# A change to a kernel

A Trainium2 kernel in raw Bass. Each change is traced through the code before it is run; then its result is given, and at the end why.

## The inputs

From the reference program:

~~~python
kernel_name = 'mk_gnn_preln_d4_gnn_r8_c9e156'
~~~

The reference program's inputs, by name, type and shape:

~~~text
x: float32 [6250, 64]
src: int32 [206250]
dst: int32 [206250]
edge_attr_8: float32 [206250, 8]
edge_type_16: int32 [206250]
edge_weight: float32 [206250]
L0_gnn_basis_msg_wt: float32 [64, 64, 16]
L0_gnn_basis_msg_bias: float32 [64, 16]
L0_gnn_basis_self_wt: float32 [64, 64, 16]
L0_gnn_basis_self_bias: float32 [64, 16]
L0_gnn_lin_comb: float32 [1, 16]
L1_gnn_weight: float32 [16, 64, 64]
L3_gnn_W_src: float32 [64, 64]
L3_gnn_b_src: float32 [64]
L3_gnn_W_tgt: float32 [64, 64]
L3_gnn_b_tgt: float32 [64]
L3_gnn_W_edge: float32 [64, 8]
L3_gnn_b_edge: float32 [64]
L3_gnn_W1: float32 [64, 192]
L3_gnn_b1: float32 [64]
L3_gnn_W2: float32 [32, 64]
L3_gnn_b2: float32 [32]
L3_gnn_W3: float32 [1, 32]
L3_gnn_b3: float32 [1]
~~~

## The kernel

This version passes the check below. Parts that the changes do not touch are left out, as marked.

~~~python
from contextlib import ExitStack
import concourse.bass as bass
from concourse import mybir
F32 = mybir.dt.float32
I32 = mybir.dt.int32
I16 = mybir.dt.int16
BF16 = mybir.dt.bfloat16
ALU = mybir.AluOpType
ACT = mybir.ActivationFunctionType
AX = mybir.AxisListType
P = 128
LN_EPS = 1e-5
L2_EPS = 1e-12
NEG_SLOPE = 0.01
G = 8
R = 4
def gnn_kernel(nc, x, src, dst, edge_attr, etype, eweight, msg_wt, msg_b, self_wt, self_b, lin, rel_w,
               W_src, b_src, W_tgt, b_tgt, W_edge, b_edge, W1, b1, W2, b2, W3, b3, out):
    N, D = x.shape
    E = src.shape[0]
    EA = edge_attr.shape[1]
    NREL = rel_w.shape[0]
    NBASE = msg_wt.shape[2]
    H2 = W2.shape[0]
    NODE_BLOCKS = -(-N // P)
    BG = 4
    NJ = -(-NODE_BLOCKS // BG)
    NB = NJ * BG
    NP = NB * P
    TILES = -(-E // P)
    assert NJ % 2 == 1 and NJ >= 5
    NC = -(-(TILES + NODE_BLOCKS - 1) // P)
    STEPS = NC * P
    assert STEPS % (G * R) == 0 and D == 64 and G * EA == 64 and H2 == 32
    NG = STEPS // G
    PAD_DST = NODE_BLOCKS * P - 1
    assert PAD_DST >= N
    DA = D + 1
    NH = 3
# ... lines 40 to 48 stand in the diff
    COLS = KP * KC
    assert COLS == NODE_BLOCKS * P and KC <= P and P % 2 == 0
    NCH = -(-(TILES + PAD_DST + 1) // P)
    ITER = NC * P // (G * R)
    SUBS = P // G
    PER_TURN = (3, 2)
# ... lines 55 to 58 left out
    BUILD_ITERS = tuple(k * SUBS // (R * t) for k, t in zip(CHUNKS, PER_TURN))
    assert all(i * R * t == k * SUBS and i <= ITER for i, k, t in zip(BUILD_ITERS, CHUNKS, PER_TURN)) and NCH <= KP
    assert all(b * R * t % (2 * SUBS) == 0 for b, t in zip(BODY, PER_TURN)) and min(BUILD_ITERS) > max(BODY)
    QS = SUBS // R
# ... lines 63 to 69 stand in the diff
            return ctx.enter_context(nc.sbuf_tensor(name, shape, dt))
        def sem(name):
            return ctx.enter_context(nc.semaphore(name))
        def dram(name, shape, dt=F32):
# ... lines 74 to 79 stand in the diff
        tab1 = dram("tab1", (NP, NREL * D))
        rec2_d = dram("rec2_d", (STEPS, RW2))
        B_d = dram("B_d", (NCH * P * COLS,))
        emb_d = dram("emb_d", (NP, D))
        tab3 = dram("tab3", (NP, 2 * D))
        X = sb("X", [P, NB * D])
        H = sb("H", [P, NB * DA])
        pair = sb("pair", [P, 2, NB * D])
        TMP = pair[:, 0, :]
        AG = pair[:, 1, :]
        Xv = X[:].rearrange("p (b f) -> p b f", f=D)
        Hv = H[:].rearrange("p (b f) -> p b f", f=DA)[:, :, 0:D]
# ... lines 92 to 101 left out
        blkR = sb("blkR", [1, STEPS], I32)
# ... lines 103 to 105 left out
        def part(words):
            used[0] += words
            assert used[0] <= BUFS * COLS
            return arena[:, used[0] - words:used[0]]
# ... lines 110 to 121 left out
        t3_0 = used[0] - pc_flat.shape[1] - STEPS
        assert t3_words <= STEPS + pc_flat.shape[1]
        T3 = arena[:, t3_0:t3_0 + t3_words].bitcast(BF16).rearrange("p (x f) -> p x f", x=3)
        tb = TO[:, R * G * P // 2:R * G * P // 2 + 3 * G * D].bitcast(BF16).rearrange("p (h k x f) -> p h k x f", h=2, k=G, x=3)
        Lw = pc_flat[:, 0:2 * G * KP].rearrange("p (h s k) -> p h s k", h=2, s=G)
# ... lines 127 to 141 stand in the diff
        tcolAll = sb("tcolAll", [P, KP], I32)
        tcol2 = sb("tcol2", [P, 2], I32)
        dcolAll = sb("dcolAll", [P, NCH])
        dcur = sb("dcur", [P, 1])
        dvI = sb("dvI", [P, NCH], I32)
# ... lines 147 to 151 left out
        s2i = sb("s2i", [P, 2, NC], I32)
        s2f = sb("s2f", [P, 2, NC])
# ... lines 154 to 159 stand in the diff
        iotaP = sb("iotaP", [P, 1])
        iotaPi = sb("iotaPi", [P, 1], I32)
        ident = sb("ident", [P, P])
        stepN = sb("stepN", [P, NC])
# ... lines 164 to 170 stand in the diff
        be = sb("be", [D, 1])
# ... lines 172 to 187 left out
        rec1f = rec1F.rearrange("p (c j) -> p c j", j=RW1)
        rec1i = rec1F.bitcast(I32).rearrange("p (c j) -> p c j", j=RW1)
        rec2f = arena[:, ST0:ST0 + NC * RW2].rearrange("p (c j) -> p c j", j=RW2)
        src_raw = pc_flat[:, 0:STEPS].bitcast(I32).rearrange("p (c j) -> p c j", j=P)
        rec_buf = (gat[:, 0:2, :].rearrange("p r f -> p (r f)"), S_flat)
# ... lines 193 to 195 left out
        edgeB = sb("edgeB", [P, 2, NC], I32)
        start = sb("start", [P, NC])
        tot = sb("tot", [P, 2])
        tile_i = sb("tile_i", [P, NC], I32)
# ... lines 200 to 217 stand in the diff
            acc_done rows_ps pass_ok out_in
# ... lines 219 to 223 left out
        b_in = [sem(f"b_in{u}") for u in range(BUFS)]
# ... lines 225 to 228 left out
        def has_nodes(j, b):
            return not isinstance(j, int) or j * BG + b < NODE_BLOCKS
        def blocks_done(j, b):
            return BG - b if not has_nodes(j, b + 1) else 1
        stair_g = [sem(f"stair_g{h}") for h in range(2)]
        stair_o = [sem(f"stair_o{h}") for h in range(2)]
        attr_o = [sem(f"attr_o{h}") for h in range(2)]
        block = ctx.enter_context(nc.Block())
        s_ = sems
        FULL = E // STEPS
        REST = E - FULL * STEPS
        NFULL = N // P
        NREST = N - NFULL * P
        TF = E // P
# ... lines 243 to 253 stand in the diff
        def wait(eng, semaphore, value):
            if not isinstance(value, int) or value > 0:
                eng.wait_ge(semaphore, value)
        def turns(eng, n, body):
# ... lines 258 to 261 left out
        def message_turns(n, eng, body):
            size, turn = BODY[n], PER_TURN[n]
            per_body = size * R * turn // SUBS
            def parts(b, k):
                at = [[(k * R + r) * turn + t for t in range(turn)] for r in range(R)]
# ... lines 267 to 274 left out
            if BUILD_ITERS[n] < ITER:
                none = [[] for r in range(R)]
                with eng.Fori(BUILD_ITERS[n], ITER - 1) as i:
                    body(i, none)
                body(ITER - 1, none)
        def next_chunk(row, pos):
            for c, at, h in row:
# ... lines 282 to 295 stand in the diff
                for h in range(2):
                    body(i * 2 + (h + 1), 1 - h)
            body(NC - 2, 1)
            body(NC - 1, 0)
# ... lines 300 to 306 stand in the diff
            sp.wait_ge(s_["zero_ok"], 2)
            load_edges(sp, src_raw, src, s_["edges_in"])
            for half, (wt, bias) in enumerate(((msg_wt, msg_b), (self_wt, self_b))):
                wv = srcT if half == 0 else rowT
# ... lines 311 to 318 stand in the diff
                         (Ae[:], W_edge), (be[:], col(b_edge)), (W1n[:], W1),
                         (W2n[0:H2, 0:D], W2), (W2n[H2:2 * H2, D:P], W2),
                         (W3n[0:1, 0:H2], W3), (W3n[1:2, H2:2 * H2], W3), (W3n[2:3, 2 * H2:3 * H2], W3), (W3n[3:4, 3 * H2:4 * H2], W3),
                         (b1r[:, 0:D], b1.rearrange("(u f) -> u f", u=1)), (b1r[:, D:P], b1.rearrange("(u f) -> u f", u=1)), (b2c[0:H2, :], col(b2)), (b2c[H2:2 * H2, :], col(b2)),
# ... lines 323 to 329 stand in the diff
            sp.dma_start(attrs[TF:TF + 1, 0:EREST], flat[TF * P * EA:E * EA].rearrange("(u j) -> u j", u=1)).then_inc(s_["rec_out"], 16)
# ... lines 331 to 339 stand in the diff
                def group(j):
                    for h in range(2):
                        sp.wait_ge(s_["proj_mv"], (n * NJ + j) * BG + (h + 1) * hb)
                        if not isinstance(j, int):
                            sp.sem_inc(s_["turns_begun"], 1)
                        sp.dma_start(tab.rearrange("(p b) f -> p b f", p=P)[:, bass.ds(j * BG + h * hb, hb), :],
                                     (stage0 if n == 0 else TO)[:, h * hb * width:(h + 1) * hb * width].rearrange("p (b f) -> p b f", f=width)).then_inc(tab_out[h], 16)
                turns(sp, NJ, group)
            tables(0, tab0, D)
# ... lines 349 to 359 stand in the diff
                sp.dma_start(Web[k * EA:(k + 1) * EA, k, :], We[:]).then_inc(s_["web_in"], 16)
            sp.dma_start(Web[2 * EA:2 * EA + 1, :, :], b1w[:].rearrange("p (t f) -> p t f", t=2)).then_inc(s_["web_in"], 16)
            def matrix_out(n):
                def quarters(c):
                    for r in range(R):
                        sp.wait_ge(s_["bev"], c * SUBS + (r + 1) * QS)
                        if not isinstance(c, int):
                            sp.sem_inc(s_["turns_begun"], 1)
                        rows = P // R * COLS
                        sp.dma_start(B_d[bass.ds(c * (P * COLS) + r * rows, rows)].rearrange("(i q x) -> q i x", q=P, x=KC),
                                     stg[:, r % 2, :].rearrange("p (i x) -> p i x", x=KC)).then_inc(b_out[r % 2], 16)
# ... lines 371 to 375 left out
            for h in range(2):
                sp.wait_ge(tab_out[h], 32 * NJ)
                sp.wait_ge(b_out[h], NCH * 2 * 16)
            sp.wait_ge(s_["l1_done"], 1)
# ... lines 380 to 385 stand in the diff
            sp.wait_ge(s_["proj_mv"], 3 * NJ * BG)
            def edge_rows(i):
                for r in range(R):
                    g = i * R + r
                    wait(sp, s_["ST_ok"], g - R + 1)
# ... lines 391 to 394 left out
                    wait(sp, s_["pre_ps"], g - R + 1)
                    sp.dma_start(attrT[0:2 * EA, r, :].rearrange("p (q e) -> p q e", e=P), attr_s[bass.ds(g, 1), :, :, :].rearrange("g q m e -> m (g q) e")).then_inc(attr_in[r], 16)
            for h in range(2):
                sp.wait_ge(tab_out[h], 48 * NJ)
# ... lines 399 to 466 left out
        def _(act):
            parts = [0]
# ... lines 469 to 478 left out
            act.dma_start(Xv[:, 0:NFULL, :], x[0:NFULL * P, :].rearrange("(b p) f -> p b f", p=P)).then_inc(s_["x_in"], 16)
            act.dma_start(Xv[0:NREST, NFULL, :], x[NFULL * P:N, :]).then_inc(s_["x_in"], 16)
            load_edges(act, rec2f[:, :, 3 * P:4 * P], eweight, s_["weights_in"])
            act.wait_ge(s_["tiles_ok"], 1)
            act.dma_start(start_d.rearrange("(p c) -> p c", c=NC), start[:]).then_inc(s_["start_out"], 16)
            act.wait_ge(s_["start_out"], 16)
            act.dma_start(startB, start_d.rearrange("(u s) -> u s", u=1).to_broadcast([P, STEPS])).then_inc(s_["start_in"], 16)
            std(0, LN_SPLIT)
            act.wait_ge(s_["mlp_T"], 1)
            act.copy(W1t[:], ps[0][0:D, 0:4 * D]).then_inc(s_["mlp_Tc"], 1)
            act.copy(W2t[:], ps[1][:, 0:2 * H2])
            act.copy(W3t[:], ps[1][:, P:P + 4]).then_inc(s_["mlp_Tc"], 2)
            act.wait_ge(s_["mlp_mm"], 1)
            act.wait_ge(s_["zero_ok"], 6)
            act.copy(W4[:], ps[2][0:DA, 0:4 * D]).then_inc(s_["mlp_c"], 1)
            act.copy(b1w[:], ps[3][0:1, P:2 * P]).then_inc(s_["mlp_c"], 1)
            act.copy(We[:], ps[3][0:EA, D:2 * D]).then_inc(s_["mlp_c"], 1)
# ... lines 496 to 529 stand in the diff
                    cols = bass.ds(j * (BG * D) + 2 * u * D, 2 * D)
                    tw = width // 2
                    act.copy((stage0 if n == 0 else TO)[:, 2 * u * tw:2 * (u + 1) * tw].rearrange("p (b f) -> p b f", b=2), two[:, :, 0:tw])
# ... lines 533 to 537 left out
                    ins.then_inc(s_["proj_mv"], 2)
# ... lines 539 to 541 left out
                width = (2 * D, NREL * D, 4 * D)[n]
                act.wait_ge(s_["ln_ok"], ln_parts - 1)
# ... lines 544 to 558 left out
                act.wait_ge(s_["ln_ok"], ln_parts)
# ... lines 560 to 571 left out
                stationary(NJ - 1, 0)
                move(NJ - 2)
# ... lines 574 to 580 stand in the diff
                r, j = pos // QS, pos % QS
                if j == 0:
# ... lines 583 to 596 stand in the diff
                    act.copy(idx[:, r, :], table[:, r * G:(r + 1) * G]).then_inc(s_["idx_ok"], 1)
                def groups(i, parts):
                    for r in range(R):
# ... lines 600 to 609 stand in the diff
                            columns_of(*ahead)
                message_turns(n, act, groups)
            def iota_bank():
                act.copy(ps[0][:, 0:P], iotaN[:]).then_inc(s_["iota_ok"], 1)
# ... lines 614 to 616 left out
            def attributes(c, h):
# ... lines 618 to 624 stand in the diff
            columns_of(0, 0)
# ... lines 626 to 631 left out
            iota_bank()
# ... lines 633 to 640 stand in the diff
                    act.copy(ET[0:rows, k * 512:k * 512 + n], ps[k][0:rows, 0:n]).then_inc(s_["ev_a"], 1)
                act.wait_ge(s_["sum_ok"], m + 1)
                for q in range(0, 7, 2):
                    act.wait_ge(s_["hop_T"], m * 7 + q + 1)
                    if q < 6:
                        act.copy(AGh[:, 4 * q:4 * q + 4, :, :], ps[(q - 1) % 8][:].rearrange("p (b h f) -> p b h f", b=4, h=2)).then_inc(s_["ag_a"], 1)
                    else:
                        act.copy(AG[:, 4 * q * D:(4 * q + 1) * D], ps[(q - 1) % 8][:, 0:D]).then_inc(s_["ag_a"], 1)
            std(0, LN_SPLIT)
            turn(2, 7)
            for r in range(R):
                act.wait_ge(s_["mm_ok"], EDGE * NG + r + 1)
                act.copy(idx[:, r, :], srcT[:, r * G:(r + 1) * G]).then_inc(s_["idx_ok"], 1)
            act.copy(ps[5][:, 0:P], iotaN[:]).then_inc(s_["iota_ok"], 1)
            regs = [act.alloc_register(f"act_blk{k}") for k in range(G)]
            for h in range(2):
                act.wait_ge(tab_out[h], 48 * NJ)
# ... lines 658 to 691 left out
        def _(pe):
# ... lines 693 to 706 left out
            pe.transpose(ps[2][0:DA, 2 * D:3 * D], At[:], ident[0:D, 0:D]).then_inc(s_["mlp_T"], 1)
# ... lines 708 to 712 left out
            pe.matmul(ps[3][0:EA, D:2 * D], Ae[:], W1t[:, 2 * D:3 * D], start=True, stop=True).then_inc(s_["mlp_mm"], 1)
            pe.wait_ge(s_["off_in"], 1)
            pe.matmul(ps[6][0:KP, 0:1], lower[0:KP, 0:KP], begs[:, 0, P - 1:P], start=True, stop=True).then_inc(s_["off_ps"], 1)
            pe.wait_ge(s_["tile_in"], 1)
            pe.transpose(ps[5][:, 0:KP], begs[:, 1, :], ident[0:KP, 0:KP]).then_inc(s_["tile_ps"], 1)
            def project(n, w, width, k):
# ... lines 719 to 758 stand in the diff
                    products(j, j)
                with pe.Fori(1, (NJ - 1) // 2) as i:
# ... lines 761 to 764 left out
            def record_columns(c, h):
                pe.wait_ge(s_["wm_ok"], c + 1)
                wait(pe, s_["cols_ok"], c)
                for f in range(3):
# ... lines 769 to 776 stand in the diff
                    ins = pe.matmul(ps[3 + j % 2][a * KP:(a + 1) * KP, i2 * KC:(i2 + 1) * KC], Lw[:, j % 2, t, :], Rc[:, j % 2, t, :],
                                    start=True, stop=True)
                ins.then_inc(s_["bmm"], 1)
# ... lines 780 to 785 stand in the diff
                        for k in range(G):
# ... lines 787 to 794 stand in the diff
                message_turns(n, pe, groups)
            pe.wait_ge(s_["mlp_c"], 3)
            pe.wait_ge(s_["w0_ok"], 1)
            project(0, W0, 2 * D, DA)
            pe.wait_ge(s_["proj_mv"], NJ * BG)
            pe.wait_ge(s_["tix_ok"], 2)
# ... lines 801 to 814 stand in the diff
            segment(1)
            for m in range(NH):
                for c in range(NCH):
                    u = m * NCH + c
                    pe.wait_ge(b_in[u % BUFS], (u // BUFS + 1) * 16)
# ... lines 820 to 901 left out
        def _(dve):
# ... lines 903 to 907 left out
            dve.memset(rec1i[:, :, P:2 * P], PAD_DST).then_inc(s_["zero_ok"], 1)
            dve.memset(src_raw, 0).then_inc(s_["zero_ok"], 1)
            dve.memset(rec1i[:, :, 2 * P:3 * P], 0).then_inc(s_["zero_ok"], 1)
# ... lines 911 to 917 stand in the diff
            dve.memset(zeroP[:], 0.0)
            dve.memset(H[:].rearrange("p (b f) -> p b f", f=DA)[:, :, D:DA], 1.0).then_inc(s_["zero_ok"], 1)
# ... lines 920 to 923 left out
            chain(dve.tensor_copy(stepN[:], tile_i[:]))
            dve.tensor_tensor(twoI[:], ident[:, 0:D], ident[:, D:P], ALU.add)
# ... lines 926 to 932 stand in the diff
            chain(dve.tensor_copy(blo[:], edgeB[:, 0, :]))
            chain(dve.tensor_copy(cnt[:], edgeB[:, 1, :]))
            chain(dve.scalar_tensor_tensor(cnt[:], cnt[:], 1.0, blo[:], ALU.add, ALU.subtract))
            chain(dve.scalar_tensor_tensor(cnt2[:], df[:, :, P - 1], 1.0, df[:, :, 0], ALU.add, ALU.subtract))
            dve.tensor_reduce(tot[:, 1:2], cnt2[:], AX.X, ALU.add)
            chain(dve.tensor_reduce(tot[:, 0:1], cnt[:], AX.X, ALU.add))
            dve.sem_inc(s_["base_mm"], 1)
# ... lines 940 to 955 left out
            dve.sem_inc(s_["tiles_ok"], 1)
# ... lines 957 to 964 left out
            parts = [0]
# ... lines 966 to 976 left out
                dve.sem_inc(s_["ln_var"], 1)
# ... lines 978 to 980 left out
                dve.sem_inc(s_["ln_ok"], 1)
# ... lines 982 to 984 left out
            dve.tensor_tensor_scan(begs[:, 0, :], ps[7][0:KP, P:2 * P], zeroP[:], 0.0, ALU.add, ALU.add).then_inc(s_["off_in"], 1)
# ... lines 986 to 993 left out
            dve.wait_ge(s_["off_ps"], 1)
            chain(dve.tensor_copy(offs[:], ps[6][0:KP, 0:1]))
            dve.tensor_scalar(begs[:, 1, :], begs[:, 0, :], offs[:, 0:1], -1.0, ALU.add, ALU.add).then_inc(s_["tile_in"], 1)
# ... lines 997 to 1006 left out
            for c in range(NC):
                last = dve.tensor_scalar(tile_i[:, c:c + 1], cnt[:, c:c + 1], float(first[c] - 1), None, ALU.add)
            chain(last)
# ... lines 1010 to 1024 stand in the diff
                dve.wait_ge(s_["stair_d"], c * 3 + 2)
                dve.tensor_scalar(fld16[h], fld[:, P:2 * P], nblk[:, 0:1], None, ALU.add)
                dve.tensor_scalar(fld[:, P:2 * P], fld[:, P:2 * P], nblk[:, 0:1], None, ALU.add).then_inc(s_["stair_f"], 1)
                dve.wait_ge(s_["stair_T"], c + 1)
# ... lines 1029 to 1035 stand in the diff
                dve.wait_ge(s_["stair_d"], c * 3 + 3)
            tiles_of(0, 0)
            tiles_of(1, 1)
            dve.wait_ge(s_["tile_ps"], 1)
            chain(dve.tensor_copy(tcolAll[:], ps[5][:, 0:KP]))
            chain(dve.tensor_copy(tcol2[:], tcolAll[:, 0:2]))
            dve.sem_inc(s_["tix_ok"], 2)
            dve.wait_ge(s_["rec2_out"], 16)
            column_turns(dve, columns)
            dve.sem_inc(s_["stair_done"], 1)
            def steps_of(t, g, width=P):
                return t[:, bass.ds(g * G, G)].rearrange("p (k u) -> p k u", u=1).to_broadcast([P, G, width])
            def iota_view(n, w):
                bank = ps[5] if n == EDGE else ps[0]
                return bank[:, 0:w].rearrange("p (u n) -> p u n", u=1).to_broadcast([P, G, w])
            def one_hot(n, g, h):
                wait(dve, s_["mm_ok"], n * NG + g + (R - 1))
                dve.tensor_tensor(S[:, h, :, :], steps_of(relT, g), iota_view(n, P), ALU.is_equal).then_inc(s_["S_ok"], 1)
            regs = [dve.alloc_register(f"dve_blk{k}") for k in range(G)]
            def accumulate(n, i, r, acc):
                dve.reg_load(regs, blkR[0:1, bass.ds(i * (R * G) + r * G, G)])
                cols = [dve.snap(x_, min_val=0, max_val=(NODE_BLOCKS - 1) * D) for x_ in regs]
                dve.wait_ge(s_["mm_ok"], i * R + (n * NG + r + R + 1))
                for k in range(G):
                    if not (isinstance(i, int) and n == 0 and (i * R + r) * G + k < 2):
                        dve.wait_ge(s_["acc_ok"], i * (R * G) + ((n * NG + r) * G + k - 1))
                    a = (acc, TMP)[k % 2][:, bass.ds(cols[k], D)]
                    dve.tensor_tensor(a, a, ps[6 + r % 2][:, k * D:(k + 1) * D], ALU.add).then_inc(s_["acc_ok"], 1)
            def record_weights(c, h):
                dve.wait_ge(rec_g[h], (c + (2 - h)) * 8)
                dve.tensor_tensor(dcur[:], recb[:, h, RW2 - 1:RW2], stepV[:, bass.ds(c, 1)], ALU.add).then_inc(s_["row_d"], 1)
                dve.wait_ge(s_["row_d"], c + 1)
                dve.scalar_tensor_tensor(recb[:, h, 3 * P:4 * P], recb[:, h, 2 * P:3 * P], dcur[:, 0:1], recb[:, h, 3 * P:4 * P],
# ... lines 1069 to 1075 stand in the diff
                if j == 0:
                    dve.wait_ge(s_["cols_ok"], c + 1)
# ... lines 1078 to 1087 stand in the diff
                dve.tensor_tensor(Lw[:, j % 2, :, :], ohp, column(2, KP), ALU.mult).then_inc(s_["lhs_ok"], 1)
            def message_pass(n, acc):
                chain(dve.memset(TMP[:], 0.0))
                dve.wait_ge(s_["iota_ok"], n + 1)
                one_hot(n, 0, 0)
                def groups(i, parts):
                    for r in range(R):
# ... lines 1095 to 1102 stand in the diff
                        accumulate(n, i, r, acc)
# ... lines 1104 to 1109 stand in the diff
                t1, t2, t3 = s1[:, blk0:blk1], s2[:, blk0:blk1], s3[:, blk0:blk1]
                per_row = t1.rearrange("p (b u) -> p b u", u=1).to_broadcast([P, blk1 - blk0, D])
                chain(dve.tensor_tensor(ab, ab, tb, ALU.add))
                chain(dve.tensor_tensor(tb, ab, ab, ALU.mult))
                chain(dve.tensor_reduce(t2, tb, AX.X, ALU.add))
                dve.sem_inc(s_["nrm_in"], 1)
                dve.wait_ge(s_["nrm_out"], part + 1)
# ... lines 1117 to 1122 left out
            dve.sem_inc(s_["l1_done"], 1)
# ... lines 1124 to 1126 left out
            dve.sem_inc(s_["emb_ok"], 1)
# ... lines 1128 to 1131 left out
            dve.sem_inc(s_["emb_ok"], 1)
# ... lines 1133 to 1146 left out
                dve.sem_inc(s_["emb_ok"], 1)
# ... lines 1148 to 1174 left out
            def scale(g, r):
# ... lines 1176 to 1182 left out
            def collect(g, r):
# ... lines 1184 to 1186 left out
                for k in range(G):
# ... lines 1188 to 1190 left out
                    part = ps[6 + r % 2][t * D:(t + 1) * D, q * P:(q + 1) * P].rearrange("p (n e) -> p n e", n=2)
# ... lines 1192 to 1237 left out
~~~

## The check

Each version is built for the chip and then run in the instruction-level simulator with its race detector on. The run must end, and the outputs must be finite and agree with the reference within bounds. A version can fail by a data race, a semaphore race, a deadlock, NaN or inf, wrong values, a read of memory that it has not written, or a refusal by the build. The simulator fills memory that was never written with NaN and refuses most reads of bytes that still belong to an earlier tile. The race detector takes semaphore waits and drains, with what follows from them, as order. Queue order serves between TensorE's matmuls and transposes, except in the row-tile case below; on another engine it does not order a compute instruction's write after an earlier compute instruction's read, whatever the distance. It also counts as data races, when nothing orders them, two engines on one PSUM bank and 32-partition quadrant, reads included; two matmuls from different row tiles of one tiling mode into one bank and quadrant; and two Pool instructions in which different Q7 cores both read or both write the same 16 partitions, the cores being counted from each operand's start partition. A wait on an engine's compute instruction covers its earlier compute instructions. Most reads of SBUF or PSUM bytes last written under another tensor's name are refused, padding included.

## Change 1, to the kernel above

~~~diff
--- before.py
+++ after.py
@@ -40,9 +40,8 @@
     assert NC % 2 == 1 and NC >= 5
     assert NB * P + P < 2 ** 15
     LN_SPLIT = 3 * BG
-    RW1 = -(-(3 * P + 1) // 16) * 16
+    RW1 = 3 * P + 1
     RW = RW1 + EA * P
-    QCOL = (3 + EA) * P
     EDGE = 2
     KP = 64
     KC = NODE_BLOCKS * P // KP
@@ -63,7 +62,7 @@
     RW2 = 4 * P + 1
     HALF0 = -(-NODE_BLOCKS // 2)
     HALF1 = NODE_BLOCKS - HALF0
-    BUFS = 4
+    BUFS = 3
     EVS = 8
     with ExitStack() as ctx:
         def sb(name, shape, dt=F32):
@@ -74,6 +73,7 @@
             return nc.dram_tensor(name, shape, dt).ap()
         rec_d = dram("rec_d", (STEPS, RW), I32)
         start_d = dram("start_d", (STEPS,))
+        blk_d = dram("blk_d", (STEPS,), I32)
         rel_d = dram("rel_d", (STEPS, P), I16)
         attr_s = dram("attr_s", (NG, G // 2, 2 * EA, P))
         tab0 = dram("tab0", (NP, D))
@@ -127,15 +127,13 @@
         Rc = pc_flat[:, 2 * G * KP:2 * G * (KP + KC)].rearrange("p (h s k) -> p h s k", h=2, s=G)
         cols = pc_flat[:, 2 * G * (KP + KC):2 * G * (KP + KC) + 6 * P].rearrange("p (h f) -> p h f", h=2)
         Bb = arena[:].rearrange("p (u w) -> p u w", u=BUFS)
-        stg = part(2 * QS * G // 2 * KC).rearrange("p (h x) -> p h x", h=2)
-        recb = part(2 * RW2).rearrange("p (h j) -> p h j", h=2)
-        HS = part(2 * BG * DA).rearrange("p (h f) -> p h f", h=2)
-        HT = part(2 * BG * P).rearrange("p (h f) -> p h f", h=2)
+        stg = sb("stg", [P, 2, QS * G // 2 * KC])
+        recb = sb("recb", [P, 2, RW2])
         ev = sb("ev", [P, EVS, D])
-        ohH = stg.rearrange("p h x -> p (h x)")[:, 0:NC * KP].rearrange("p (c n) -> p c n", c=NC)
-        ohL = stg.rearrange("p h x -> p (h x)")[:, NC * KP:NC * (KP + P)].rearrange("p (c n) -> p c n", c=NC)
+        ohH = stg[:].rearrange("p h x -> p (h x)")[:, 0:NC * KP].rearrange("p (c n) -> p c n", c=NC)
+        ohL = stg[:].rearrange("p h x -> p (h x)")[:, NC * KP:NC * (KP + P)].rearrange("p (c n) -> p c n", c=NC)
         assert NC * (KP + P) <= 2 * QS * G // 2 * KC
-        stg_flat = stg.rearrange("p h x -> p (h x)")
+        stg_flat = stg[:].rearrange("p h x -> p (h x)")
         attrT = stg_flat[0:2 * EA + 1, 0:R * G * P // 2].rearrange("p (r m) -> p r m", r=R)
         low1 = stg_flat[:, R * G * P // 2:R * G * P // 2 + G * D]
         low2 = stg_flat[:, R * G * P // 2 + G * D:R * G * P // 2 + G * D + G * D // 2]
@@ -154,6 +152,8 @@
         begs = sb("begs", [KP, 2, P])
         offs = sb("offs", [KP, 1])
         zeroP = sb("zeroP", [KP, P])
+        HS = sb("HS", [P, 2, BG * DA])
+        HT = sb("HT", [DA, 2, BG * P])
         raw = TO[:, 0:R * G * P // 2].bitcast(I16).rearrange("p (r e) -> p r e", r=R)
         iotaN = sb("iotaN", [P, P])
         iotaI = sb("iotaI", [P, P], I32)
@@ -164,7 +164,7 @@
         lower = sb("lower", [P, P])
         linB = sb("linB", [DA, NBASE])
         W0 = sb("W0", [DA, 2 * D])
-        WR = sb("WR", [2 * D, NREL * D])
+        WR = sb("WR", [D, NREL * D])
         As = sb("As", [D, DA])
         At = sb("At", [D, DA])
         Ae = sb("Ae", [D, EA])
@@ -200,18 +200,18 @@
         tcol = sb("tcol", [P, 2], I32)
         nblk = sb("nblk", [P, 1])
         blkf = sb("blkf", [P, 1])
-        blkw = sb("blkw", [P, 1])
+        blki = sb("blki", [P, 2], I32)
         eo = (TO[:, 0:EA * P], TO[:, EA * P:2 * EA * P])
         fld = TO[:, 2 * EA * P:2 * EA * P + 3 * P]
         fld16 = [TO[:, 2 * EA * P + 3 * P + h * P // 2:2 * EA * P + 3 * P + (h + 1) * P // 2].bitcast(I16) for h in range(2)]
         stage0 = ev[:].rearrange("p u f -> p (u f)")[:, 0:BG * D]
-        zeros = recb.rearrange("p h j -> p (h j)").bitcast(I32)
+        zeros = recb[:].rearrange("p h j -> p (h j)").bitcast(I32)
         ps = [ctx.enter_context(nc.psum_tensor(f"ps{i}", [P, 512], F32)) for i in range(8)]
         SEMS = """
             src_rows gathers_begun turns_begun zero_ok pool_const const_ok edges_in w_in w0_ok rel_in mlp_in mlp_T
             mlp_Tc mlp_mm mlp_c web_in rec_out start_out start_in base_mm tcol_ok stair_f stair_T stair_e
-            lhs_a types_in weights_in tiles_ok stair_done dve stair_d x_in ln_var ln_std ln_ok hs_ok hT_ps ht_ok proj_ps
-            half_ps half_mv proj_mv nrm_in nrm_out idx_ok pc_ok rec2_out beg_oh beg_ps off_in off_ps tile_in tile_ps iota_ok
+            types_in weights_in tiles_ok blk_in stair_done dve stair_d x_in ln_var ln_std ln_ok hs_ok hT_ps ht_ok proj_ps
+            proj_mv nrm_in nrm_out idx_ok pc_ok rec2_out beg_oh beg_ps off_in off_ps tile_in tile_ps iota_ok
             tix_ok row_d wm_ok recT cols_ok ohp_ok lhs_ok bmm bev l1_done emb_ok emb_out hop_mm sum_ok ev_a ev_d
             hop_T ag_a ag_d
             mm_ok S_ok acc_ok esc_ok ST_ok t3_ok ones_ok tb_ok pre_ps low1_ok h1_ok h2_ps h2_sum low2_ok h2_ok e_ps ge_ok
@@ -243,11 +243,9 @@
         EREST = (E - TF * P) * EA
         assert 0 < EREST and STEPS - TF - 1 <= P and P * EA <= 2 * RW2
         RC, RJ = REST // P, REST % P
-        EVEN = FULL // 16 * 16
-        assert 0 < RC < NC and RJ > 0 and 0 < EVEN < FULL
+        assert 0 < RC < NC and RJ > 0
         def load_edges(eng, view, a, semaphore):
-            for p0, p1 in ((0, EVEN), (EVEN, FULL)):
-                eng.dma_start(view[p0:p1], a[p0 * STEPS:p1 * STEPS].rearrange("(p c j) -> p c j", c=NC, j=P)).then_inc(semaphore, 16)
+            eng.dma_start(view[0:FULL], a[0:FULL * STEPS].rearrange("(p c j) -> p c j", c=NC, j=P)).then_inc(semaphore, 16)
             last = a[FULL * STEPS:E]
             eng.dma_start(view[FULL:FULL + 1, 0:RC, :], last[0:RC * P].rearrange("(p c j) -> p c j", p=1, j=P)).then_inc(semaphore, 16)
             eng.dma_start(view[FULL:FULL + 1, RC, 0:RJ], last[RC * P:REST].rearrange("(p j) -> p j", p=1)).then_inc(semaphore, 16)
@@ -282,14 +280,6 @@
                 if at == pos and not (isinstance(c, int) and c == NCH - 1):
                     return c + 1, 1 - h
             return None
-        def by_scalar(n, t):
-            return n == 0 and t == 1
-        def weighted(n, g, t):
-            if by_scalar(n, t):
-                return s_["lhs_a"], g + 1
-            if n == 0:
-                return s_["lhs_ok"], g * 2 + (1 + (t > 1))
-            return s_["lhs_ok"], g * PER_TURN[1] + (NG * 2 + t + 1)
         def column_turns(eng, body):
             body(0, 0)
             with eng.Fori(0, (NC - 3) // 2) as i:
@@ -300,7 +290,7 @@
         @block.sync
         def _(sp):
             for h in range(2):
-                sp.sem_inc(stair_o[h], 16)
+                sp.sem_inc(stair_o[h], 32)
                 sp.sem_inc(attr_o[h], 16)
             sp.wait_ge(s_["zero_ok"], 1)
             load_edges(sp, rec1i[:, :, P:2 * P], dst, s_["edges_in"])
@@ -311,8 +301,7 @@
                 sp.dma_start(wv[0:D, 0:D * NBASE].bitcast(F32), wt.rearrange("i o b -> i (o b)")).then_inc(s_["w_in"], 16)
                 sp.dma_start(wv[D:DA, 0:D * NBASE].bitcast(F32), bias.rearrange("(u o) b -> u (o b)", u=1)).then_inc(s_["w_in"], 16)
             sp.dma_start(linB[:], lin.to_broadcast([DA, NBASE])).then_inc(s_["w_in"], 16)
-            for t in range(2):
-                sp.dma_start(WR[t * D:(t + 1) * D, :].rearrange("i (r o) -> i r o", r=NREL), rel_w.rearrange("r i o -> i r o")).then_inc(s_["rel_in"], 16)
+            sp.dma_start(WR[:].rearrange("i (r o) -> i r o", r=NREL), rel_w.rearrange("r i o -> i r o")).then_inc(s_["rel_in"], 16)
             col = lambda a: a.rearrange("(p u) -> p u", u=1)
             sp.wait_ge(s_["zero_ok"], 6)
             for o, i in ((As[:, 0:D], W_src), (As[:, D:DA], col(b_src)), (At[:, 0:D], W_tgt), (At[:, D:DA], col(b_tgt)),
@@ -323,7 +312,7 @@
                          (b2c[2 * H2:3 * H2, :], col(b2)), (b2c[3 * H2:4 * H2, :], col(b2)),
                          (b3c[:], b3.rearrange("(u v) -> u v", u=1).to_broadcast([P, 1]))):
                 sp.dma_start(o, i).then_inc(s_["mlp_in"], 16)
-            attrs = rec_d[:, 0:EA * P]
+            attrs = rec_d[:, RW1:RW]
             flat = edge_attr.bitcast(I32).rearrange("e a -> (e a)")
             for t0, t1 in ((0, TF // 2), (TF // 2, TF)):
                 sp.dma_start(attrs[t0:t1, :], flat[t0 * P * EA:t1 * P * EA].rearrange("(t j) -> t j", j=P * EA)).then_inc(s_["rec_out"], 16)
@@ -331,9 +320,9 @@
             sp.dma_start(attrs[TF:TF + 1, EREST:P * EA], zeros[0:1, 0:P * EA - EREST]).then_inc(s_["rec_out"], 16)
             sp.dma_start(attrs[TF + 1:STEPS, :], zeros[0:STEPS - TF - 1, 0:P * EA]).then_inc(s_["rec_out"], 16)
             sp.wait_ge(s_["tiles_ok"], 1)
-            sp.wait_ge(s_["types_in"], 64)
-            sp.dma_start(rec_d.rearrange("(p c) j -> p c j", c=NC)[:, :, EA * P:RW], rec1i).then_inc(s_["rec_out"], 16)
-            sp.wait_ge(s_["weights_in"], 64)
+            sp.wait_ge(s_["types_in"], 48)
+            sp.dma_start(rec_d.rearrange("(p c) j -> p c j", c=NC)[:, :, 0:RW1], rec1i).then_inc(s_["rec_out"], 16)
+            sp.wait_ge(s_["weights_in"], 48)
             sp.dma_start(rec2_d.rearrange("(p c) j -> p c j", c=NC), rec2f).then_inc(s_["rec2_out"], 16)
             def tables(n, tab, width):
                 hb = BG // 2
@@ -349,11 +338,14 @@
             def column_out(c, h):
                 sp.wait_ge(s_["stair_f"], c + 1)
                 sp.dma_start(rel_d[bass.ds(c * P, P), :], fld16[h]).then_inc(stair_o[h], 16)
+                sp.dma_start(blk_d[bass.ds(c * P, P)].rearrange("(p u) -> p u", u=1), blki[:, h:h + 1]).then_inc(stair_o[h], 16)
                 sp.wait_ge(s_["stair_e"], c + 1)
                 sp.dma_start(attr_s[bass.ds(c * (P // G), P // G), :, :, :].rearrange("g q (t a) e -> (g q t) (a e)", t=2), eo[h]).then_inc(attr_o[h], 16)
             column_turns(sp, column_out)
             for h in range(2):
-                sp.wait_ge(stair_o[h], 16 * (NC // 2 + 2 - h))
+                sp.wait_ge(stair_o[h], 32 * (NC // 2 + 2 - h))
+            sp.dma_start(blkR[:], blk_d.rearrange("(u s) -> u s", u=1)).then_inc(s_["blk_in"], 16)
+            for h in range(2):
                 sp.wait_ge(attr_o[h], 16 * (NC // 2 + 2 - h))
             sp.wait_ge(s_["mlp_c"], 3)
             for k in range(2):
@@ -380,6 +372,9 @@
             for m in range(NH):
                 for c in range(NCH):
                     u = m * NCH + c
+                    if c == BUFS:
+                        sp.wait_ge(s_["emb_ok"], m + 2)
+                        sp.dma_start(emb_d.rearrange("(p b) f -> p (b f)", p=P), AG[:]).then_inc(s_["emb_out"], 16)
                     wait(sp, s_["hop_mm"], u - BUFS + 1)
                     sp.dma_start(Bb[:, u % BUFS, :], B_d[c * P * COLS:(c + 1) * P * COLS].rearrange("(p x) -> p x", p=P)).then_inc(b_in[u % BUFS], 16)
             tables(2, tab3, 2 * D)
@@ -496,34 +491,22 @@
             def turn(n, ln_parts):
                 def stage(j, q):
                     wait(act, s_["hT_ps"], n * NJ + j - 1)
-                    if n == 1:
-                        act.copy(HS[:, q, 0:BG * D].rearrange("p (b f) -> p b f", b=BG), Hv[:, bass.ds(j * BG, BG), :]).then_inc(s_["hs_ok"], 1)
-                    else:
-                        act.copy(HS[:, q, :], H[:, bass.ds(j * (BG * DA), BG * DA)]).then_inc(s_["hs_ok"], 1)
+                    act.copy(HS[:, q, :], H[:, bass.ds(j * (BG * DA), BG * DA)]).then_inc(s_["hs_ok"], 1)
                 def stationary(j, q):
                     act.wait_ge(s_["hT_ps"], n * NJ + j + 1)
                     wait(act, s_["proj_ps"], (n * NJ + j - 1) * BG)
-                    if n == 1:
-                        act.copy(HT[:, q, 0:BG * D], ps[q][:, 0:BG * D]).then_inc(s_["ht_ok"], 1)
-                    else:
-                        act.copy(HT[0:DA, q, :], ps[q][0:DA, :]).then_inc(s_["ht_ok"], 1)
+                    act.copy(HT[:, q, :], ps[q][0:DA, :]).then_inc(s_["ht_ok"], 1)
                 def move_pair(j, u):
                     if n != 1 or has_nodes(j, 2 * u):
                         wait(act, tab_out[u], (n * NJ + j) * 16)
                     if n == 1:
-                        pair_of = [b for b in (2 * u, 2 * u + 1) if has_nodes(j, b)]
-                        if not pair_of:
-                            return
-                        for w in range(2):
-                            if w == 0:
-                                act.wait_ge(s_["half_ps"], j * 2 + (u + 1))
-                            else:
-                                act.wait_ge(s_["proj_ps"], (n * NJ + j) * BG + 2 * u + 2)
-                            for b in pair_of:
+                        for b in (2 * u, 2 * u + 1):
+                            if not has_nodes(j, b):
+                                continue
+                            act.wait_ge(s_["proj_ps"], (n * NJ + j) * BG + b + 1)
+                            for w in range(2):
                                 ins = act.copy(TO[:, b * NREL * D + w * 512:b * NREL * D + (w + 1) * 512], ps[2 + 2 * (b % 2) + w][:])
-                            if w == 0:
-                                ins.then_inc(s_["half_mv"], 1)
-                        ins.then_inc(s_["proj_mv"], sum(blocks_done(j, b) for b in pair_of))
+                            ins.then_inc(s_["proj_mv"], blocks_done(j, b))
                         return
                     act.wait_ge(s_["proj_ps"], (n * NJ + j) * BG + 2 * u + 2)
                     two = ps[2 + u][:, 0:2 * width].rearrange("p (b f) -> p b f", b=2)
@@ -574,7 +557,7 @@
                 move(NJ - 1)
             def columns_of(c, h):
                 act.wait_ge(s_["recT"], c + 1)
-                wait(act, s_["bmm"], (c - 1) * SUBS)
+                wait(act, s_["lhs_ok"], (c - 1) * SUBS)
                 act.copy(cols[:, h, :], ps[1][:, 0:3 * P]).then_inc(s_["cols_ok"], 1)
             def matrix_part(c, pos):
                 act.wait_ge(s_["bmm"], c * SUBS + (pos + 1))
@@ -583,14 +566,6 @@
                     wait(act, b_out[r % 2], c * 32 + r // 2 * 16)
                 w = G // 2 * KC
                 act.copy(stg[:, r % 2, j * w:(j + 1) * w], ps[3 + j % 2][:, 0:w]).then_inc(s_["bev"], 1)
-            def weight_part(c, h, j):
-                u = c * SUBS + j
-                ohp = ps[2 + 3 * (j % 2)][:].rearrange("p (s k) -> p s k", s=G)
-                act.wait_ge(s_["ohp_ok"], u + 1)
-                for k in range(G):
-                    at = 2 * P + j * G + k
-                    ins = act.activation(Lw[:, j % 2, k, :], ohp[:, k, :], ACT.Copy, scale=cols[:, h, at:at + 1])
-                ins.then_inc(s_["lhs_a"], 1)
             def message_pass(n, table):
                 for r in range(R):
                     act.wait_ge(s_["mm_ok"], n * NG + r + 1)
@@ -600,10 +575,7 @@
                         if not (isinstance(i, int) and i == ITER - 1):
                             act.wait_ge(s_["mm_ok"], i * R + (n * NG + R + r + 1))
                             act.copy(idx[:, r, :], table[:, bass.ds((i * R + (R + r)) * G, G)]).then_inc(s_["idx_ok"], 1)
-                        for t, (c, pos, h) in enumerate(parts[r]):
-                            if by_scalar(n, t + 1):
-                                later = parts[r][t + 1]
-                                weight_part(later[0], later[2], later[1])
+                        for c, pos, h in parts[r]:
                             matrix_part(c, pos)
                         ahead = next_chunk(parts[r], 9)
                         if ahead:
@@ -618,7 +590,7 @@
                 act.wait_ge(stair_g[h], (c + 2 - h) * 8)
                 act.wait_ge(attr_o[h], c * 8 + (16 - 8 * h))
                 act.copy(eo[h].rearrange("p (a e) -> p a e", a=EA),
-                         rec_buf[h][:, 0:EA * P].rearrange("p (e a) -> p a e", a=EA)).then_inc(s_["stair_e"], 1)
+                         rec_buf[h][:, RW1:RW].rearrange("p (e a) -> p a e", a=EA)).then_inc(s_["stair_e"], 1)
             act.wait_ge(s_["rec2_out"], 16)
             column_turns(act, attributes)
             act.wait_ge(s_["stair_done"], 1)
@@ -633,8 +605,6 @@
             message_pass(1, rowT)
             std(0, NB)
             for m in range(NH):
-                act.wait_ge(s_["emb_ok"], m + 2)
-                act.dma_start(emb_d.rearrange("(p b) f -> p (b f)", p=P), AG[:]).then_inc(s_["emb_out"], 16)
                 act.wait_ge(s_["hop_mm"], (m + 1) * NCH)
                 for k in range(0, 7, 2):
                     rows, n = (P, 512) if k < 6 else (D, P)
@@ -719,40 +689,25 @@
                 def turn(j, q):
                     pe.wait_ge(s_["hs_ok"], n * NJ + j + 1)
                     wait(pe, s_["ht_ok"], n * NJ + j - 1)
-                    for b in range(BG if n != 1 else BG // 2):
-                        if n == 1:
-                            ins = pe.transpose(ps[q][:, b * P:(b + 1) * P], HS[:, q, b * P:(b + 1) * P], ident[:])
-                        else:
-                            ins = pe.transpose(ps[q][0:DA, b * P:(b + 1) * P], HS[:, q, b * DA:(b + 1) * DA], ident[:])
+                    for b in range(BG):
+                        ins = pe.transpose(ps[q][0:DA, b * P:(b + 1) * P], HS[:, q, b * DA:(b + 1) * DA], ident[:])
                     ins.then_inc(s_["hT_ps"], 1)
                 def products(j, q):
                     pe.wait_ge(s_["ht_ok"], n * NJ + j + 1)
-                    if n == 1:
-                        for u in range(BG // 2):
-                            pair_of = [b for b in (2 * u, 2 * u + 1) if has_nodes(j, b)]
-                            if not pair_of:
-                                continue
-                            for w0 in range(0, width, 512):
-                                if w0 == 0:
-                                    wait(pe, s_["half_mv"], j * 2 + u)
-                                else:
-                                    pe.wait_ge(s_["proj_mv"], (n * NJ + j) * BG + 2 * u)
-                                for b in pair_of:
-                                    t = b % 2
-                                    ins = pe.matmul(ps[2 + 2 * t + w0 // 512][:], HT[t * D:(t + 1) * D, q, u * P:(u + 1) * P],
-                                                    w[t * D:(t + 1) * D, w0:w0 + 512], start=True, stop=True)
-                                    if w0 + 512 >= width:
-                                        ins.then_inc(s_["proj_ps"], blocks_done(j, b))
-                                if w0 == 0:
-                                    ins.then_inc(s_["half_ps"], 1)
-                        return
                     for b in range(BG):
                         if width <= 256:
                             bank, c0 = 2 + b // 2, (b % 2) * width
                             if b % 2 == 0:
                                 wait(pe, s_["proj_mv"], (n * NJ + j) * BG + b - 2)
                             ins = pe.matmul(ps[bank][:, c0:c0 + width], HT[0:k, q, b * P:(b + 1) * P], w[0:k, :], start=True, stop=True)
-                            ins.then_inc(s_["proj_ps"], 1)
+                        elif not has_nodes(j, b):
+                            continue
+                        else:
+                            wait(pe, s_["proj_mv"], (n * NJ + j) * BG + b - 1)
+                            for w0 in range(0, width, 512):
+                                ins = pe.matmul(ps[2 + 2 * (b % 2) + w0 // 512][:], HT[0:k, q, b * P:(b + 1) * P], w[0:k, w0:w0 + 512],
+                                                start=True, stop=True)
+                        ins.then_inc(s_["proj_ps"], blocks_done(j, b) if width > 256 else 1)
                 turn(0, 0)
                 for j in (0, 1):
                     turn(j + 1, 1 - j)
@@ -769,8 +724,8 @@
                     g0 = (0, 1, 3)[f] * P
                     ins = pe.transpose(ps[1][:, f * P:(f + 1) * P], recb[:, h, g0:g0 + P], ident[:])
                 ins.then_inc(s_["recT"], 1)
-            def matrix_part(n, g, t, c, j):
-                pe.wait_ge(*weighted(n, g, t))
+            def matrix_part(c, j):
+                pe.wait_ge(s_["lhs_ok"], c * SUBS + (j + 1))
                 wait(pe, s_["bev"], c * SUBS + (j - 1))
                 for t in range(G):
                     a, i2 = t % 2, t // 2
@@ -780,6 +735,8 @@
             def segment(n):
                 def groups(i, parts):
                     for r in range(R):
+                        for c, pos, h in parts[r]:
+                            matrix_part(c, pos)
                         pe.wait_ge(gather_ok[r], i * (16 * G) + (n * (NG // R) + 1) * 16 * G)
                         pe.wait_ge(s_["S_ok"], i * R + n * NG + r + 1)
                         wait(pe, s_["acc_ok"], (i * R + n * NG + r - 1) * G)
@@ -787,8 +744,6 @@
                             ins = pe.matmul(ps[6 + r % 2][:, k * D:(k + 1) * D], S[:, r % 2, k, :], gat[:, r, k * D:(k + 1) * D],
                                             start=True, stop=True)
                         ins.then_inc(s_["mm_ok"], 1)
-                        for t, (c, pos, h) in enumerate(parts[r]):
-                            matrix_part(n, i * R + r, t, c, pos)
                         ahead = next_chunk(parts[r], 9)
                         if ahead:
                             record_columns(*ahead)
@@ -801,14 +756,14 @@
             def columns(c, h):
                 pe.wait_ge(s_["stair_f"], c + 1)
                 for f in range(3):
-                    pe.transpose(ps[4][:, f * P:(f + 1) * P], fld[:, f * P:(f + 1) * P], ident[:])
-                pe.matmul(ps[4][0:1, 3 * P:4 * P], blkw[:], ident[:], start=True, stop=True).then_inc(s_["stair_T"], 1)
+                    ins = pe.transpose(ps[4][:, f * P:(f + 1) * P], fld[:, f * P:(f + 1) * P], ident[:])
+                ins.then_inc(s_["stair_T"], 1)
             column_turns(pe, columns)
             pe.wait_ge(s_["stair_done"], 1)
             pe.wait_ge(s_["iota_ok"], 1)
             record_columns(0, 0)
             segment(0)
-            pe.wait_ge(s_["rel_in"], 32)
+            pe.wait_ge(s_["rel_in"], 16)
             pe.wait_ge(s_["bev"], BUILT0 * SUBS)
             project(1, WR, NREL * D, D)
             pe.wait_ge(s_["iota_ok"], 2)
@@ -911,7 +866,6 @@
             dve.memset(rec2f[:, :, 3 * P:4 * P], 0.0).then_inc(s_["zero_ok"], 1)
             dve.memset(Xv[:, NFULL:NB, :], 0.0).then_inc(s_["zero_ok"], 1)
             dve.memset(zeros, 0)
-            dve.memset(rec1f[:, :, 3 * P + 1:RW1], 0.0)
             dve.memset(W2n[:], 0.0)
             dve.memset(W3n[:], 0.0)
             dve.memset(Web[:], 0.0)
@@ -926,7 +880,7 @@
             dve.sem_inc(s_["const_ok"], 1)
             pv, cv, dstv, srcv = rec2f[:, :, 0:P], rec2f[:, :, P:2 * P], rec2f[:, :, 2 * P:3 * P], rec1i[:, :, 0:P]
             dv, df = rec1i[:, :, P:2 * P], dstv
-            dve.wait_ge(s_["edges_in"], 16 * 8)
+            dve.wait_ge(s_["edges_in"], 16 * 6)
             chain(dve.tensor_copy(dstv, dv))
             dve.tensor_scalar(edgeB[:, 0, :], dv[:, :, 0], 7, None, ALU.logical_shift_right)
             chain(dve.tensor_scalar(edgeB[:, 1, :], dv[:, :, P - 1], 7, None, ALU.logical_shift_right))
@@ -1010,15 +964,15 @@
             def tiles_of(c, h):
                 dve.tensor_copy(tcol[:, h:h + 1], tile_i[:, bass.ds(c, 1)]).then_inc(s_["tcol_ok"], 1)
             def columns(c, h):
-                rec = rec_buf[h][:, EA * P:RW].bitcast(I32)
+                rec = rec_buf[h][:].bitcast(I32)
                 dve.wait_ge(stair_g[h], (c + 2 - h) * 8)
-                dve.wait_ge(stair_o[h], c * 8 + (16 - 8 * h))
-                dve.tensor_tensor(blkf[:], rec_buf[h][:, QCOL:QCOL + 1], stepN[:, bass.ds(c, 1)], ALU.add)
+                dve.wait_ge(stair_o[h], c * 16 + (32 - 16 * h))
+                dve.tensor_tensor(blkf[:], rec_buf[h][:, RW1 - 1:RW1], stepN[:, bass.ds(c, 1)], ALU.add)
                 dve.tensor_copy(fld[:, 0:P], rec[:, 0:P])
                 dve.tensor_copy(fld[:, P:2 * P], rec[:, P:2 * P])
                 dve.tensor_copy(fld[:, 2 * P:3 * P], rec[:, 2 * P:3 * P]).then_inc(s_["stair_d"], 1)
                 dve.wait_ge(s_["stair_d"], c * 3 + 1)
-                dve.tensor_scalar(blkw[:], blkf[:], float(D), None, ALU.mult)
+                dve.tensor_scalar(blki[:, h:h + 1], blkf[:], float(D), None, ALU.mult)
                 dve.tensor_scalar(nblk[:], blkf[:], -float(P), None, ALU.mult)
                 dve.scalar_tensor_tensor(fld[:, 2 * P:3 * P], fld[:, 0:P], float(NREL), fld[:, 2 * P:3 * P],
                                          ALU.mult, ALU.add).then_inc(s_["stair_d"], 1)
@@ -1029,7 +983,6 @@
                 dve.wait_ge(s_["stair_e"], c + 1)
                 if not (isinstance(c, int) and c >= NC - 2):
                     tiles_of(c + 2, h)
-                dve.tensor_copy(blkR[0:1, bass.ds(c * P, P)], ps[4][0:1, 3 * P:4 * P])
                 dve.tensor_copy(srcT[:, bass.ds(c * P, P)], ps[4][:, 0:P])
                 dve.tensor_copy(relT[:, bass.ds(c * P, P)], ps[4][:, P:2 * P])
                 dve.tensor_copy(rowT[:, bass.ds(c * P, P)], ps[4][:, 2 * P:3 * P]).then_inc(s_["stair_d"], 1)
@@ -1069,7 +1022,7 @@
                                          ALU.is_equal, ALU.mult).then_inc(s_["wm_ok"], 1)
                 dve.tensor_copy(dcolAll[:, bass.ds(c, 1)], dcur[:])
                 dve.tensor_copy(tcol2[:, h:h + 1], tcolAll[:, bass.ds(c + 2, 1)]).then_inc(s_["tix_ok"], 1)
-            def matrix_part(n, t, c, h, j):
+            def matrix_part(c, h, j):
                 def column(f, w):
                     s0 = f * P + j * G
                     return cols[:, h, s0:s0 + G].rearrange("p (k u) -> p k u", u=1).to_broadcast([P, G, w])
@@ -1078,10 +1031,6 @@
                 u = c * SUBS + j
                 ohp = ps[2 + 3 * (j % 2)][:].rearrange("p (s k) -> p s k", s=G)
                 wait(dve, s_["bmm"], u - 1)
-                if by_scalar(n, t):
-                    dve.tensor_tensor(Rc[:, j % 2, :, :], column(1, KC), iota_view(0, KC), ALU.is_equal)
-                    dve.tensor_tensor(ohp, column(0, KP), iota_view(0, KP), ALU.is_equal).then_inc(s_["ohp_ok"], 1)
-                    return
                 dve.tensor_tensor(ohp, column(0, KP), iota_view(0, KP), ALU.is_equal).then_inc(s_["ohp_ok"], 1)
                 dve.tensor_tensor(Rc[:, j % 2, :, :], column(1, KC), iota_view(0, KC), ALU.is_equal)
                 dve.wait_ge(s_["ohp_ok"], u + 1)
@@ -1095,8 +1044,8 @@
                         g = i * R + r
                         if not (isinstance(g, int) and g == NG - 1):
                             one_hot(n, g + 1, (r + 1) % 2)
-                        for t, (c, pos, h) in enumerate(parts[r]):
-                            matrix_part(n, t, c, h, pos)
+                        for c, pos, h in parts[r]:
+                            matrix_part(c, h, pos)
                         ahead = next_chunk(parts[r], 6)
                         if ahead:
                             record_weights(*ahead)
@@ -1104,6 +1053,7 @@
                 message_turns(n, dve, groups)
                 dve.wait_ge(s_["acc_ok"], (n + 1) * NG * G)
             record_weights(0, 0)
+            dve.wait_ge(s_["blk_in"], 16)
             message_pass(0, AG)
             for part, (blk0, blk1) in enumerate(((0, LN_SPLIT), (LN_SPLIT, NB))):
                 xb, ab, tb = Xv[:, blk0:blk1], AGv[:, blk0:blk1], TMPv[:, blk0:blk1]
~~~

### Trace

1. The hunks in diff order.
- `RW1` 400 → 385, `QCOL` removed, `BUFS` 4 → 3, new DRAM `blk_d`.
- `stg`, `recb`, `HS` and `HT` leave `arena` for tensors of their own.
- `WR` has D rows; `blkw` becomes `blki`; semaphores `lhs_a`, `half_ps` and `half_mv` go, `blk_in` comes.
- `load_edges`: three DMAs, not four. `by_scalar` and `weighted` go.
- sync: `stair_o` in units of 32, one `rel_w` load, `rec_d` column order swapped, `blk_d` out and `blkR` in, `emb_d` write moved here.
- scalar: `turn`/`move_pair` lose the n == 1 pairing, `columns_of` waits on `lhs_ok`, `weight_part` goes.
- tensor: `turn`/`products` work per block, `matrix_part` waits on `lhs_ok` and moves ahead of the message matmuls, `blkw` matmul goes.
- vector: pad memset goes, counts 6 for 8, `blki` written, `matrix_part` has one path, wait on `blk_in`.

2. Sizes. The scalar hop loop moves six 512-column pieces on 128 rows and one 128-column piece on 64 rows, so NODE_BLOCKS = 49, NJ = 13, COLS = 6272, KC = 98, SUBS = 16, QS = 4. Dropping one arena buffer frees 25,088 bytes per partition. New tensors take 12,544 (`stg`) + 4,104 (`recb`) + 2,080 (`HS`) + 4,096 (`HT`) = 22,824 bytes. SBUF falls by about 2 KB. Does `assert used[0] <= BUFS * COLS` still hold at 18,816 words? The four parts that leave were 5,706 words, but the other `part` calls are left out, so the sum cannot be formed.

3. Records. Each row is [0:385] record, [385:1409] attributes. Vector reads `RW1 - 1` = 384, the same logical column as the old `QCOL` = EA*P + 384. Scalar reads `RW1:RW`. Both DMAs together write all columns, and `zeros` has 1026 words for P*EA = 1024. The layout agrees.

4. Loads. Two `load_edges` calls give 6 * 16 on `edges_in`; `types_in` and `weights_in` give 48. The waits ask for 96, 48 and 48, the full totals, as the Trainium skill's page "DMA: Bandwidth & Descriptors" requires. `rel_in` 16 matches one DMA.

5. Stair semaphores. `stair_o[0]` starts at 32. The vector wait for c = 0 is 32, for c = 2 it is 64 = 32 + two DMAs. For h = 1, c = 1 asks 16 + 16 = 32 and c = 3 asks 64. The last sync wait is 32*(NC//2 + 2 - h), equal to the start value plus 32 per use. `blki` is written before the instruction that increments `stair_f`, and rewritten only after the `stair_o` wait. `blkR` is loaded after both totals, and vector waits on `blk_in` before message_pass(0). This closes.

6. Hop stream with BUFS = 3. For m = 1, c = 2, sync waits `hop_mm` ≥ NCH, which is hop 0 complete. At c = 3 it waits `emb_ok` ≥ 3 and writes `emb_d` before asking for `hop_mm` ≥ NCH + 1. Sync therefore demands no hop-1 product before it writes hop 1's embeddings. The pool side that reads `emb_d` is left out.

7. Project 1. Block b uses banks 2 + 2*(b%2) and the next one. Tensor waits `proj_mv` ≥ base + b - 1, which is block b - 2 moved, the earlier user of those banks. Scalar waits `proj_ps` ≥ base + b + 1. For j = 12 only b = 0 has nodes and both sides count 4. `HT` has DA rows and the operands use 64 or 65. This closes.

8. Chunk building, vector. Each part u now performs `ohp`, `Rc`, then `Lw` with `.then_inc(s_["lhs_ok"], 1)`. Tensor waits `lhs_ok` ≥ u + 1. One increment per part, so the count agrees. `columns_of` waits `lhs_ok` ≥ (c - 1)*SUBS, the last reader of the `cols` half used by c - 2, so that closes too.

9. The moved tensor loop. For each r, tensor now runs `for c, pos, h in parts[r]: matrix_part(c, pos)` and only afterwards waits for the gather and issues the matmuls with `ins.then_inc(s_["mm_ok"], 1)`. Can every wait in those parts be met before that `mm_ok`? `PER_TURN = (3, 2)`, and `at = [[(k * R + r) * turn + t for t in range(turn)] ...]` gives three consecutive positions per group in pass 0.

10. First group by hand, n = 0, i = 0, r = 0, c = 0, parts j = 0, 1, 2. Tensor's `wait(pe, s_["bev"], c * SUBS + (j - 1))` asks -1 for j = 0 and 0 for j = 1, both skipped. For j = 2 it asks `bev` ≥ 1. `bev` rises only in scalar's `matrix_part`, one per evacuated part; sync's waits c*SUBS + (r+1)*QS count it from zero.

11. Where does scalar evacuate part 0? In its group 0, it first executes `act.wait_ge(s_["mm_ok"], i * R + (n * NG + R + r + 1))`, which is `mm_ok` ≥ 5, then copies `idx`, then calls `matrix_part(c, pos)`.

12. Is `mm_ok` already at 5? The opening of scalar's message_pass waits `mm_ok` ≥ 1..4 before the first index copies. Those copies feed the first gathers, so the semaphore starts at R = 4 by a line left out. Vector's `accumulate` for group 0 waits for R + 1 = 5 as proof that matmul group 0 is complete, so the start value is not above 4. The fifth increment is the message matmul of group 0.

13. The cycle: tensor holds at part 2 for `bev` ≥ 1; scalar holds before part 0 for `mm_ok` = 5; that increment lies behind part 2 on tensor's in-order stream. The PE reorder window pulls only LDWEIGHTS ahead, as "TensorE: Matmul & The Clock Gate" states, so nothing escapes. Before the change the message matmul preceded the parts, so `mm_ok` reached 5 first and scalar could evacuate.

14. Does the index copy's exception help? It skips the wait only at i == ITER - 1, while the first parts come at i = 0. Nor does vector help: it never increments `bev` or `mm_ok`. Pass 1 with two parts would need only the previous group's evacuation and would run, but pass 0 is never left.

15. Weighing. The arena assert is the remaining uncertainty, and it would strike earlier as a build refusal. Record layout, stair counts and projection counts close. The cycle in step 13 holds on every schedule at the first group of pass 0, with finite values and no race needed. The forecast is a deadlock between tensor and scalar over `bev` and `mm_ok`.

Verdict before the run: it deadlocks (chance of passing: 4 in 100).

### Result

The version deadlocked.

~~~text
DeadlockException: Deadlock detected!
simulate(): machine quiescent with 48 timeline(s) still parked — deadlock:
  core 0 I-1039: parked on SemWait { wait: SyncWait { sync_type: semaphore, id: 142, ant_name: Some("idx_ok"), wait_mode: sem_ge_imm, wait_value: Some(5), wait_reg: None }, receive_overhead_ns: 8 }
  core 0 I-223: parked on SemWait { wait: SyncWait { sync_type: semaphore, id: 160, ant_name: Some("bev"), wait_mode: sem_ge_reg, wait_value: None, wait_reg: Some("SP_tmp_220") }, receive_overhead_ns: 0 }
  core 0 I-33930: parked on SemWait { wait: SyncWait { sync_type: semaphore, id: 171, ant_name: Some("mm_ok"), wait_mode: sem_ge_imm, wait_value: Some(5), wait_reg: None }, receive_overhead_ns: 11 }
  core 0 I-5668: parked on SemWait { wait: SyncWait { sync_type: semaphore, id: 171, ant_name: Some("mm_ok"), wait_mode: sem_ge_imm, wait_value: Some(5), wait_reg: None }, receive_overhead_ns: 8 }
[cut]
~~~

## Trying a fix

Step 13 found this cycle. The two `mm_ok` waits for 5 (I-33930, I-5668) match scalar's index copy and vector's `accumulate`; `idx_ok` 5 is starved behind them, and sync's register wait on `bev` too. Tensor's own wait is not shown, as the message is cut. `mm_ok` must rise before part 2.

~~~diff
--- before.py
+++ after.py
@@ -736,6 +736,4 @@
                 def groups(i, parts):
                     for r in range(R):
-                        for c, pos, h in parts[r]:
-                            matrix_part(c, pos)
                         pe.wait_ge(gather_ok[r], i * (16 * G) + (n * (NG // R) + 1) * 16 * G)
                         pe.wait_ge(s_["S_ok"], i * R + n * NG + r + 1)
@@ -745,4 +743,6 @@
                                             start=True, stop=True)
                         ins.then_inc(s_["mm_ok"], 1)
+                        for c, pos, h in parts[r]:
+                            matrix_part(c, pos)
                         ahead = next_chunk(parts[r], 9)
                         if ahead:
~~~

The message matmuls of group 0 need only the gather and `S_ok`, so `mm_ok` reaches 5; scalar then evacuates part 0 and tensor's wait for `bev` at part 2 is met. The single `lhs_ok` count and all other changed lines stay. No count or space changes. The risk is a fault hidden later, chiefly in the three-buffer hop stream and the moved `emb_d` write, whose readers are left out. Chance of passing: 85 in 100.

The patched version passed the check.

The pass confirms the cycle and the cure; the patched version was not run on a chip. "`mm_ok` must rise before part 2" is false as a rule: scalar's `matrix_part` waits for `bmm`, not `mm_ok`, so its parts could also go ahead of `act.wait_ge(s_["mm_ok"], ...)`. The patch gives up one part of the change, tensor's parts ahead of the message matmuls. Assigning the two `mm_ok` waits to scalar and vector is likely, as the message names no engine.

## Why change 1 failed

The deciding rule is that each engine runs its stream in order and stops at an unmet wait. It comes from the Trainium skill's pages: MATMULs keep program order and ScalarE is strict FIFO. Before change 1 the message matmul came ahead of the parts on tensor, which protected scalar's order of wait first, evacuation second. The same cycle would hang a chip.

The trace in hindsight. The forecast was right, and by the real cause, with steps 10 to 13 deciding it.

Step 2 is false in "The scalar hop loop moves six 512-column pieces": `range(0, 7, 2)` gives scalar three such pieces and the 128-column one. The derived 49 blocks and 98 columns still hold.

Step 3 is false in "Both DMAs": five DMAs fill the attribute columns and one fills the record columns; all columns are still written.

Step 12 inferred the start value 4 of `mm_ok` from the printed waits, as the line that sets it is left out; the parked waits for 5 agree with it. The arena assert of steps 2 and 15 held, since the version built and ran. The pool side left open in step 6 raised nothing in the simulated pass of the patched version.

To carry over. When work is moved ahead of a signalling instruction on one in-order engine, check each wait in the moved work against what the other engine must receive before it can satisfy that wait. Count by the largest batch per turn: here the cycle needs the third part, and two parts per group would get through.
